# A change to a kernel

A Trainium2 kernel in raw Bass for eight cores. Each change is traced through the code before it is run; then its result is given, and at the end why.

## The inputs

The reference program's inputs, by name, type and shape, before any split over the cores:

~~~text
x: float32 [4, 256, 128]
ctx_768: float32 [4, 64, 96]
L0_xattn_ln1_g: float32 [128]
L0_xattn_ln1_b: float32 [128]
L0_xattn_ln2_g: float32 [128]
L0_xattn_ln2_b: float32 [128]
L0_xattn_ln3_g: float32 [128]
L0_xattn_ln3_b: float32 [128]
L0_xattn_sa_wq: float32 [128, 128]
L0_xattn_sa_bq: float32 [128]
L0_xattn_sa_wk: float32 [128, 128]
L0_xattn_sa_bk: float32 [128]
L0_xattn_sa_wv: float32 [128, 128]
L0_xattn_sa_bv: float32 [128]
L0_xattn_sa_wo: float32 [128, 128]
L0_xattn_sa_bo: float32 [128]
L0_xattn_ca_wq: float32 [128, 128]
L0_xattn_ca_bq: float32 [128]
L0_xattn_ca_wk: float32 [128, 96]
L0_xattn_ca_bk: float32 [128]
L0_xattn_ca_wv: float32 [128, 96]
L0_xattn_ca_bv: float32 [128]
L0_xattn_ca_wo: float32 [128, 128]
L0_xattn_ca_bo: float32 [128]
L0_xattn_mlp_w1: float32 [512, 128]
L0_xattn_mlp_b1: float32 [512]
L0_xattn_mlp_w2: float32 [128, 512]
L0_xattn_mlp_b2: float32 [128]
L1_xattn_Wq1: float32 [128, 1024]
L1_xattn_Wk1: float32 [128, 1024]
L1_xattn_Wv1: float32 [128, 1024]
L1_xattn_Wo1: float32 [1024, 128]
L1_xattn_bo1: float32 [128]
L1_xattn_Wq2: float32 [128, 1024]
L1_xattn_Wk2: float32 [96, 1024]
L1_xattn_Wv2: float32 [96, 1024]
L1_xattn_Wo2: float32 [1024, 128]
L1_xattn_bo2: float32 [128]
L1_xattn_Wp: float32 [128, 1024]
L1_xattn_bp: float32 [1024]
L1_xattn_Wf: float32 [512, 128]
L1_xattn_bf: float32 [128]
L1_xattn_g1: float32 [128]
L1_xattn_b1: float32 [128]
L1_xattn_g2: float32 [128]
L1_xattn_b2: float32 [128]
L1_xattn_g3: float32 [128]
L1_xattn_b3: float32 [128]
~~~

## The kernel

This version passes the check below. Parts that the changes do not touch are left out, as marked.

~~~python
from contextlib import ExitStack
import numpy as np
import concourse.mybir as mybir
F32 = mybir.dt.float32
F32R = mybir.dt.float32r
ACT = mybir.ActivationFunctionType
ALU = mybir.AluOpType
AX_X = mybir.AxisListType.X
P = 128
NCORES = 8
BATCH, TOK, D = 4, 256, 128
SHARES = NCORES // BATCH
QT = TOK // P
KEYS, CTX = 64, 96
H = 16
HD0, HD1 = 8, 64
HP = H // 2
NT0 = H // 4
FF = 512
FK = FF // P
EPS = 1e-5
SCALE0, SCALE1 = HD0 ** -0.5, HD1 ** -0.5
BANK = 512
RING = 7
ACT_ROWS = (0,)
WARM = 9
R = 32
V0C, V1C = HD0 + 1, HD1 + 1
PHASES = ["sa0", "ca0", "ff0", "sa1", "ca1", "ff1"]
def offsets(cols):
    out, at = {}, 0
    for name, n in cols.items():
        out[name] = at
        at += n
    return out, at
VEC_COLS = {"ident": P, **{f"g{n}": 1 for n in range(6)}, **{f"b{n}": 1 for n in range(6)},
            "bq": 1, "bk": 1, "bk_part": NT0, "part": NT0, "cbq": 1, "cbk": 1, "b1m": FK, "bp": 2 * FK,
            "mask": H, "bv": 1, "cbv": 1, "one_hot": NT0}
VEC_AT, VEC_N = offsets(VEC_COLS)
ROWS = ["bo0", "cbo0", "b2m", "bo1", "bo2", "bf"]
WA_AT, WA_N = offsets({"wq0": P, "wk0": P, "wv0": P})
WB_AT, WB_N = offsets({"wo0": P, "cwq0": P, "cwo0": P, "w1": FF, "w2": FF})
WC_AT, WC_N = offsets({"wq1": H * HD1, "wk1": H * HD1, "wv1": H * HD1})
WD_AT, WD_N = offsets({"wo1": H * HD1, "wo2": H * HD1, "wp": 2 * FF, "wf": FF})
ORDER = """
sa0: ln ln nm nm T pre: hot sa0: T pre: hot hot sa0: q0 k0 v0 v0 b0 b0 c0 b0 e0 b0 pv0 c0 b0 e0 b0 pv0 o0 c0 b0 pre: ck0 sa0: e0 b0 pv0 o0 c0 e0 pv0 o0 pre: cv1 sa0: o0 oT ca0: ln ln sa0: oT wo0 ca0: nm sa0: wo0 pre: ck1 ca0: up nm T pre: hot ca0: T up q0c q0c n0 n0 pre: qk ca0: x0 s0 a0 x0 pre: hot hot hot ca0: a0 pvc0 pre: hot ca0: pvc0 o0 o0 ff0: ln ca0: oT oT ff0: ln nm ca0: wo0 wo0 pre: g1 ff0: nm up T T w1 up w1 sa1: ln ff0: w1 sa1: ln nm nm ff0: w1 w2 pre: qk hot sa1: T T split split t1 t1 up v1 v1 b1 b1 t1 v1 t1 b1 mc v1 b1 c1 c1 c1 up c1 pv1 mc pv1 c1 c1 c1 c1 pv1 o1 pv1 o1 o1 wo1 ca1: ln sa1: o1 ca1: nm up sa1: wo1 wo1 wo1 pre: vw ca1: T s1 s1 pre: hot ca1: s1 nr nr s1 pT pre: hot hot ca1: pT nr pre: hot ca1: pvc1 nr pT pT ff1: ln ca1: pvc1 pvc1 pvc1 pre: hot hot ff1: nm up pre: hot hot hot ff1: T wp wp wp wp w2
"""
def schedule():
    out, counts, phase = [], {}, None
    for token in ORDER.split():
        if token.endswith(":"):
            phase = token[:-1]
            continue
        i = counts.get((token, phase), 0)
        counts[token, phase] = i + 1
        out.append((token, phase, i))
    return out
SCHEDULE = schedule()
NE = 9
EXPS = [(s, k) for s in SCHEDULE if s[0] in ("e0", "c1", "pT", "s0") for k in range({"e0": 4, "s0": 4}.get(s[0], 1))]
def reader(step):
    kind, ph, i = step
    return {"e0": ("pv0", ph, i), "c1": ("pv1", ph, i // 2), "pT": ("pvc1", ph, i), "s0": ("pvc0", ph, 1)}[kind]
assert all(SCHEDULE.index(("nm", ph, i)) < SCHEDULE.index((kind, ph, i)) for kind, ph, i in SCHEDULE if kind == "up")
assert all(SCHEDULE.index(reader(old[0])) < SCHEDULE.index(new[0]) for old, new in zip(EXPS, EXPS[NE:]))
assert SCHEDULE.index(("s0", "ca0", 0)) < SCHEDULE.index(("a0", "ca0", 0)) < SCHEDULE.index(("x0", "ca0", 1))
class Tally:
    def __init__(self, **incs):
        self.start, self.incs, n = {}, incs, 0
        for s in SCHEDULE:
            self.start[s] = n
            n += incs.get(s[0], 0)
    def at(self, step, k=None):
        return self.start[step] + (self.incs[step[0]] if k is None else k)
class Ring:
    def __init__(self, size, **uses):
        self.use, per_bank, n = {}, [0] * size, 0
        for s in SCHEDULE:
            for k in range(uses.get(s[0], 0)):
                per_bank[n % size] += 1
                self.use[s, k] = (n % size, per_bank[n % size])
                n += 1
            if s[0] == "hot":
                self.use[s, 0] = (n % size, per_bank[n % size] + 1)
def build(nc, x_in, ctx_in, wa_in, wb_in, wc_in, wd_in, kv0_in, kv1_in, vec_in, rows_in, out):
    ln_n = Tally(ln=3)
    rstd_n = Tally(ln=1)
    z_n = Tally(nm=1)
    hi_n = Tally(q0=1, k0=1, q0c=1, t1=1, wp=1)
    banks = Ring(RING, T=1, v0=1, q0=1, k0=1, b0=2, c0=4, pv0=1, o0=1, oT=1, wo0=1, ck0=1, ck1=1, cv1=1, g1=2, vw=2, q0c=1, mc=1,
                 pvc0=1, n0=2, x0=1, s0=4, w1=1, qk=2, t1=1, v1=1, b1=2, c1=1, pv1=1, o1=1, s1=1, pT=1, wp=1)
    s1_nth = {step: n for n, step in enumerate(s for s in SCHEDULE if s[0] == "s1")}
    slot_of = {(*s, k): n % NE for n, (s, k) in enumerate(EXPS)}
    ctx = ExitStack()
    with ctx:
        def sb(name, shape, dt=F32):
            return ctx.enter_context(nc.sbuf_tensor(name, shape, dt))
        def sem(name):
            return ctx.enter_context(nc.semaphore(name))
        wa, wb, wc, wd = sb("wa", [P, WA_N]), sb("wb", [P, WB_N]), sb("wc", [P, WC_N]), sb("wd", [P, WD_N])
        kv0, kv1 = sb("kv0", [CTX, 2 * D]), sb("kv1", [P, 3, H * HD1])
        vec, rows = sb("vec", [P, VEC_N]), sb("rows", [P, len(ROWS), D])
        ct = sb("ct", [CTX, 2, KEYS])
        identr = sb("identr", [P, P], F32R)
        select_row = sb("select_row", [P, NT0, P], F32R)
        x, xb, z = sb("x", [P, QT, D]), sb("xb", [P, QT, D]), sb("z", [P, QT, D])
        stats, mv, ve, rstd = sb("stats", [P, QT, 6]), sb("mv", [P, QT, 2]), sb("ve", [P, QT]), sb("rstd", [P, QT])
        minus_half = sb("minus_half", [P, 1])
        h = sb("h", [P, TOK])
        qf, qh, kf = sb("qf", [P, TOK]), sb("qh", [P, TOK], F32R), sb("kf", [P, TOK])
        kp, kph = sb("kp", [P, NT0, TOK]), sb("kph", [P, NT0, TOK], F32R)
        mx0 = sb("mx0", [P, QT, NT0, 4], F32R)
        v32 = sb("v32", [P, QT, H, R])
        sums0 = sb("sums0", [P, NT0, TOK])
        rden0 = sb("rden0", [P, 2, H])
        on0, onT0 = sb("on0", [P, QT, H, HD0]), sb("onT0", [P, TOK])
        kc, kx, kxh = sb("kc", [P, KEYS]), sb("kx", [P, H, KEYS]), sb("kxh", [P, H, KEYS], F32R)
        maskx = sb("maskx", [P, H, KEYS], F32R)
        mxc, augc = sb("mxc", [P, QT, H, HD0], F32R), sb("augc", [P, TOK], F32R)
        vb0 = sb("vb0", [P, HP, R])
        qc, qch = sb("qc", [P, TOK]), sb("qch", [P, TOK], F32R)
        kb1 = sb("kb1", [P, HP, P])
        g1 = sb("g1", [P, H * KEYS])
        vb1, vw = sb("vb1", [P, HP, P]), sb("vw", [P, HP, P])
        rsum, rrow = sb("rsum", [P, 4, 4]), sb("rrow", [P, 4, 4])
        mxq = sb("mxq", [P, 4, 4])
        less = kp
        pq = v32[:].rearrange("p t h r -> p (t h r)").rearrange("p (n c) -> p n c", n=NT0)
        wvh, wvl = sb("wvh", [P, H * HD1], F32R), sb("wvl", [P, H * HD1], F32R)
        hh, hl = sb("hh", [P, TOK], F32R), sb("hl", [P, TOK], F32R)
# ... lines 131 to 136 left out
        gT = sb("gT", [P, FK, TOK])
        onT1 = gT[:].rearrange("p k t -> p (k t)").rearrange("p (w q) -> p w q", w=HP)
        ge = sb("ge", [P, FK, P])
        blank = sb("blank", [P, BANK], F32R)
        unused = sb("unused", [P, 5])
        probs = sb("probs", [P, NE, BANK])
        bank = [ctx.enter_context(nc.psum_tensor(f"bank{i}", [P, BANK], F32)) for i in range(RING + 1)]
        sums = bank[RING]
        x_loaded, vec_loaded, rows_loaded = sem("x_loaded"), sem("vec_loaded"), sem("rows_loaded")
        wa_loaded = sem("wa_loaded")
        wb_loaded, wc_loaded, wd_loaded = sem("wb_loaded"), sem("wc_loaded"), sem("wd_loaded")
        ctx_loaded, kv1_loaded = sem("ctx_loaded"), sem("kv1_loaded")
        stored = sem("stored")
        bank_full = [sem(f"bank_full{i}") for i in range(RING)]
        bank_taken = [sem(f"bank_taken{i}") for i in range(RING)]
        sums_full = sem("sums_full")
        half_set, blank_zeroed = sem("half_set"), sem("blank_zeroed")
        ident_set = sem("ident_set")
        mx1_zeroed, kb1_zeroed = sem("mx1_zeroed"), sem("kb1_zeroed")
        v32_made, v65_made = sem("v32_made"), sem("v65_made")
        vb0_made, vb1_zeroed, select_row_set, kx_set = sem("vb0_made"), sem("vb1_zeroed"), sem("select_row_set"), sem("kx_set")
        kp_set, kph_set = sem("kp_set"), sem("kph_set")
        kc_set, mxc_zeroed, first_scores = sem("kc_set"), sem("mxc_zeroed"), sem("first_scores")
        ln_step, rstd_set, z_set = sem("ln_step"), sem("rstd_set"), sem("z_set")
        xb_set, x_set = sem("xb_set"), sem("x_set")
        hi_set, h_split, wv_split = sem("hi_set"), sem("h_split"), sem("wv_split")
        mxq_set, pq_set = sem("mxq_set"), sem("pq_set")
        first_probs = sem("first_probs")
        row_step, row_normed, last_row_normed = sem("row_step"), sem("row_normed"), sem("last_row_normed")
        norm_step = sem("norm_step")
        def v(name, i=0, n=1):
            at = VEC_AT[name] + i
            return vec[:, at:at + n]
        def w(name, a, b):
            tile, at = next((t, o) for t, o in ((wa, WA_AT), (wb, WB_AT), (wc, WC_AT), (wd, WD_AT)) if name in o)
            return tile[:, at[name] + a:at[name] + b]
        def spread(ap, n):
            return ap.unsqueeze(len(ap.shape)).broadcast_to([*ap.shape, n])
        def tile(t):
            return slice(t * P, (t + 1) * P)
        def taken(step, k=0):
            s, n = banks.use[step, k]
            return bank_taken[s], n
        def rows_at(i):
            return 2 * (i + 1) - sum(k <= i for k in ACT_ROWS)
        ident = v("ident", 0, P)
        own_tiles = {"sa0": QT, "ca0": QT, "ff0": QT, "sa1": 1, "ca1": 1, "ff1": 1}
# ... lines 184 to 187 left out
        def updated(ph, t):
            return taken(("wo0", ph, t)) if ph in ("sa0", "ca0") else (x_set, x_nth[ph, t])
        block = ctx.enter_context(nc.Block())
        @block.sync
        def _(sp):
# ... lines 193 to 201 left out
            sp.dma_start(wd[:], wd_in).then_inc(wd_loaded, 16)
            sp.wait_ge(*updated("ff1", 0))
            sp.dma_start(out, x[:, 0, :]).then_inc(stored, 16)
            sp.wait_ge(stored, 16)
        @block.tensor
        def _(pe):
            def free(step, k=0):
                s, n = banks.use[step, k]
                if n > 1:
                    pe.wait_ge(bank_taken[s], n - 1)
                return bank[s], bank_full[s]
            def three(dst, a, b, start=True, stop=True):
                for n, (p, q) in enumerate(((0, 0), (0, 1), (1, 0))):
                    ins = pe.matmul(dst, a[p], b[q], start=start and n == 0, stop=stop and n == 2)
                return ins
            def residual(ph, t, dst):
                pe.wait_ge(xb_set, xb_nth[ph, t])
                pe.matmul(dst, ident, xb[:, t, :], start=t == 0 or ph in ("sa0", "ca0"), stop=False, skip_group_check=True)
# ... lines 220 to 223 left out
            for step in SCHEDULE:
                kind, ph, i = step
                if kind == "T":
                    pe.wait_ge(z_set, z_n.at(("nm", ph, i)))
                    ps, full = free(step)
                    pe.transpose(ps[:, 0:P], z[:, i, :], ident).then_inc(full, 1)
                elif kind in ("q0", "k0"):
# ... lines 231 to 233 left out
                    pe.matmul(ps[:, 0:TOK], w("w" + kind, 0, P), h[:], start=True, stop=True).then_inc(full, 1)
                elif kind == "v0":
                    pe.wait_ge(*taken(("T", ph, QT - 1)))
                    pe.wait_ge(wa_loaded, 16)
                    ps, full = free(step)
                    pe.matmul(ps[:, 0:D], h[:, tile(i)], w("wv0", 0, D), start=True, stop=True).then_inc(full, 1)
                elif kind == "b0":
                    n, half = divmod(i, 2)
                    pe.wait_ge(hi_set, max(hi_n.at(("q0", ph, 0)), hi_n.at(("k0", ph, 0))))
                    if n:
                        pe.wait_ge(kph_set, n)
                    two = [free(step, k) for k in range(2)]
                    for q in range(QT):
                        for g, (ps, full) in enumerate(two):
                            r = R * (2 * half + g)
                            ins = pe.matmul(ps[:, q * TOK:(q + 1) * TOK], qh[r:r + R, tile(q)], kph[r:r + R, n, :],
                                            start=True, stop=True, tile_position=(r, 0))
                            if q == QT - 1:
                                ins.then_inc(full, 1)
                elif kind == "c0":
                    pe.wait_ge(*taken(("q0", ph, 0)))
                    pe.wait_ge(kp_set, i + 1)
                    four = [free(step, g) for g in range(4)]
                    for k in range(QT):
                        for g, (ps, _) in enumerate(four):
                            r = slice(R * g, R * g + R)
                            pe.matmul(ps[:, k * TOK:(k + 1) * TOK], kp[r, i, tile(k)], qf[r, :], start=k == 0, stop=False,
                                      tile_position=(R * g, 0), skip_group_check=True)
                elif kind == "e0":
                    if i == 0:
                        pe.wait_ge(ident_set, 1)
                    for g in range(4):
                        pe.wait_ge(*taken(("b0", ph, 2 * i + g // 2), g % 2))
                        b, _ = banks.use[("c0", ph, i), g]
                        for q in range(QT):
                            ins = pe.matmul(bank[b][:].rearrange("p (k q) -> p k q", k=QT)[:, :, tile(q)],
                                            mx0[:, q, i, g:g + 1].broadcast_to([P, P]),
                                            identr[:].unsqueeze(1).broadcast_to([P, QT, P]), start=False, stop=True, skip_group_check=True)
                        ins.then_inc(bank_full[b], 1)
                elif kind == "pv0":
                    pe.wait_ge(*taken(("c0", ph, i), 3))
                    if i == 0:
                        pe.wait_ge(*taken(("v0", ph, QT - 1)))
                    ps, full = free(step)
                    for k in range(QT):
                        for g in range(4):
                            slot = slot_of["e0", ph, i, g]
                            ins = pe.matmul(ps[R * g:R * g + R, 0:TOK], v32[:, k, 4 * g + i, :], probs[:, slot, k * TOK:(k + 1) * TOK],
                                            start=k == 0, stop=k == QT - 1, tile_position=(0, R * g))
                    ins.then_inc(full, 1)
                elif kind == "pvc0":
                    pe.wait_ge(*taken(("s0", ph, 0), 3) if i else (first_probs, 1))
                    pe.wait_ge(*taken(("ck0", "pre", 0)))
                    ps, full = free(step)
                    for half in range(2):
                        for pp in range(4):
                            pair = 4 * half + pp
                            at = pair % 2 * TOK + i * P
                            ins = pe.matmul(ps[R * pp:R * pp + R, tile(half)], vb0[:, pair, :], probs[:, slot_of["s0", ph, 0, pair // 2], at:at + P],
                                            start=True, stop=True, tile_position=(0, R * pp))
                    ins.then_inc(full, 1)
                elif kind == "o0":
                    pe.wait_ge(*taken(("pv0" if ph == "sa0" else "pvc0", ph, i)))
                    ps, full = free(step)
                    for q in range(QT):
                        ins = pe.transpose(ps[:, tile(q)], sums0[:, i, tile(q)], ident)
                    ins.then_inc(full, 1)
                elif kind == "oT":
                    pe.wait_ge(*taken(("o0", ph, NT0 - 1 if ph == "sa0" else i)))
                    ps, full = free(step)
                    pe.transpose(ps[:, 0:P], on0[:, i].rearrange("p h d -> p (h d)"), ident).then_inc(full, 1)
                elif kind == "wo0":
                    ps, full = free(step)
                    residual(ph, i, ps[:, 0:D])
                    pe.wait_ge(*taken(("oT", ph, i)))
                    pe.wait_ge(wb_loaded, 16)
                    pe.matmul(ps[:, 0:D], onT0[:, tile(i)], w("wo0" if ph == "sa0" else "cwo0", 0, D), start=False, stop=True,
                              skip_group_check=True).then_inc(full, 1)
                elif kind == "ck0":
                    pe.wait_ge(ctx_loaded, 48)
# ... lines 314 to 330 left out
                elif kind == "vw":
                    pe.wait_ge(*taken(("cv1", "pre", 0)))
                    pe.wait_ge(wd_loaded, 16)
                    for k in range(2):
# ... lines 335 to 339 left out
                elif kind == "g1":
                    pe.wait_ge(*taken(("ck1", "pre", 0)))
                    for k in range(2):
                        ps, full = free(step, k)
# ... lines 344 to 350 left out
                elif kind == "n0":
                    pe.wait_ge(hi_set, hi_n.at(("q0c", ph, i)))
                    pe.wait_ge(kx_set, 3)
                    for k in range(2):
                        ps, full = free(step, k)
                        pe.matmul(ps[:], qch[:, tile(i)], kxh[:].rearrange("p h k -> p (h k)")[:, k * BANK:(k + 1) * BANK], start=True, stop=True).then_inc(full, 1)
                elif kind == "s0":
                    pe.wait_ge(*taken(("q0c", ph, QT - 1)))
                    four = [free(step, g) for g in range(4)]
                    for j in range(2):
# ... lines 361 to 364 left out
                elif kind == "x0":
                    pe.wait_ge(*taken(("n0", ph, i), 1))
                    ps, full = free(step)
                    pe.matmul(ps[:, 0:P], mxc[:, i].rearrange("p h d -> p (h d)"), identr[:], start=True, stop=True).then_inc(full, 1)
                elif kind == "a0":
                    pe.wait_ge(*taken(("x0", ph, i)))
                    for j in range(2):
                        for g in range(4):
# ... lines 373 to 377 left out
                            if j == 1:
                                ins.then_inc(bank_full[b] if i == QT - 1 else first_scores, 1)
                elif kind == "mc":
                    pe.wait_ge(*taken(("b1", ph, 2 * i + 1), 1))
                    ps, full = free(step)
                    for n in range(4):
                        ins = pe.matmul(ps[:, tile(n)], mx1[:, i, n, :], identr[:], start=True, stop=True)
                    ins.then_inc(full, 1)
                elif kind == "s1":
                    ps, full = free(step)
                    pe.wait_ge(*taken(("T", ph, 0)))
                    pe.wait_ge(*taken(("g1", "pre", 0), i // 2))
                    pe.matmul(ps[:, 0:TOK], h[:, 0:P], g1[:, i * TOK:(i + 1) * TOK], start=True, stop=True).then_inc(full, 1)
                elif kind == "pT":
                    n = s1_nth["s1", ph, i]
# ... lines 393 to 401 left out
                elif kind == "w1":
                    pe.wait_ge(*taken(("T", ph, QT - 1)))
                    ps, full = free(step)
                    pe.matmul(ps[:, 0:TOK], w("w1", i * P, i * P + P), h[:], start=True, stop=True).then_inc(full, 1)
                elif kind == "w2":
                    tiles, name, source = (QT, "w2", "w1") if ph == "ff0" else (1, "wf", "wp")
# ... lines 408 to 425 left out
                elif kind == "t1":
                    pe.wait_ge(*taken(("T", ph, 0)))
                    pe.wait_ge(*taken(("qk", "pre", i // 2), 1))
                    ps, full = free(step)
                    for n in range(4):
                        ins = pe.matmul(ps[:, tile(n)], wqk[:, 4 * i + n, :], h[:, 0:P], start=True, stop=True)
                    ins.then_inc(full, 1)
                elif kind == "v1":
# ... lines 434 to 436 left out
                    ps, full = free(step)
                    three(ps[:], [a[:, tile(t)] for a in (hh, hl)], [a[:, half * BANK:(half + 1) * BANK] for a in (wvh, wvl)]).then_inc(full, 1)
                elif kind == "b1":
                    pe.wait_ge(hi_set, hi_n.at(("t1", ph, i)))
                    pe.wait_ge(h_split, 2 * QT)
                    for k in range(2):
# ... lines 443 to 446 left out
                elif kind == "c1":
                    n, t = divmod(i, QT)
                    pe.wait_ge(select_row_set, 1)
                    pe.wait_ge(*taken(("t1", ph, n)))
                    pe.wait_ge(*taken(("mc", ph, n // 2)))
                    ps, full = free(step)
                    three(ps[:], (hh[:, tile(t)], hl[:, tile(t)]), [a[:, 4 * n:4 * n + 4, :].rearrange("p n q -> p (n q)") for a in (th, tl)], stop=False)
                    pe.matmul(ps[:], select_row[:, n, :], aug1[:, n // 2, :], start=False, stop=True).then_inc(full, 1)
                elif kind == "pv1":
                    ps, full = free(step)
                    pe.wait_ge(*taken(("c1", ph, 2 * i + 1)))
                    if i == 0:
                        pe.wait_ge(*taken(("v1", ph, 3)))
                    for n in range(4):
                        for t in range(QT):
                            ins = pe.matmul(ps[:, n * V1C:(n + 1) * V1C], probs[:, slot_of["c1", ph, QT * i + t, 0], tile(n)], v65[:, t, 4 * i + n, :],
                                            start=t == 0, stop=t == QT - 1)
                    ins.then_inc(full, 1)
                elif kind == "pvc1":
                    if i == 0:
                        residual(ph, 0, sums[:, 0:D])
                    pe.wait_ge(*taken(("pT", ph, i)))
                    pe.wait_ge(*taken(("vw", "pre", 0), i // 2))
                    for pp in range(2):
                        ins = pe.matmul(sums[:, 0:D], probs[:, slot_of["pT", ph, i, 0], tile(pp)], vw[:, 2 * i + pp, :], start=False, stop=i == 3 and pp == 1,
# ... lines 472 to 474 left out
                elif kind == "o1":
                    pe.wait_ge(*taken(("pv1", ph, i)))
                    ps, full = free(step)
                    for pp in range(2):
                        ins = pe.transpose(ps[:, tile(pp)], on1[:, 4 * i + 2 * pp:4 * i + 2 * pp + 2, :].rearrange("p h d -> p (h d)"), ident)
                    ins.then_inc(full, 1)
                elif kind == "wo1":
                    if i == 0:
                        pe.wait_ge(*updated("ff0", QT - 1))
                        residual(ph, 0, sums[:, 0:D])
                    pe.wait_ge(*taken(("o1", ph, i)))
                    pe.wait_ge(wd_loaded, 16)
                    for k in (2 * i, 2 * i + 1):
# ... lines 488 to 496 left out
                        ins = pe.matmul(ps[:, tile(n)], w("wp", a, a + P), h[:, 0:P], start=True, stop=True)
                    ins.then_inc(full, 1)
        @block.scalar
        def _(act):
            def filled(step, k=0):
                s, n = banks.use[step, k]
                act.wait_ge(bank_full[s], n)
                return bank[s], bank_taken[s]
            def load_table(func, n):
                act.activation(unused[:, n:n + 1], unused[:, 4:5], func)
            act.dma_start(vec[:], vec_in).then_inc(vec_loaded, 16)
            act.wait_ge(half_set, 2)
            load_table(ACT.Exp, 0)
            act.wait_ge(vec_loaded, 16)
            act.activation(identr[:], ident, ACT.Copy).then_inc(ident_set, 1)
            for step in SCHEDULE:
                kind, ph, i = step
                if kind == "v0":
                    ps, done = filled(step)
                    act.wait_ge(v32_made, 2)
                    act.activation(v32[:, i, :, 0:HD0], ps[:, 0:D].rearrange("p (h d) -> p h d", h=H), ACT.Copy).then_inc(done, 1)
                elif kind == "q0":
                    ps, _ = filled(step)
                    act.activation(qh[:], ps[:, 0:TOK], ACT.Identity, bias=v("bq")).then_inc(hi_set, 1)
                elif kind == "k0":
                    ps, done = filled(step)
                    act.activation(kph[:, 0, :], ps[:, 0:TOK], ACT.Identity, bias=v("bk_part"), scale=v("part")).then_inc(hi_set, 1)
                    act.activation(kf[:], ps[:, 0:TOK], ACT.Identity, bias=v("bk")).then_inc(done, 1)
                elif kind == "e0":
                    for g in range(4):
                        ps, done = filled(("c0", ph, i), g)
                        act.activation(probs[:, slot_of[(*step, g)], :], ps[:], ACT.Exp, scale=SCALE0).then_inc(done, 1)
                elif kind == "c1":
                    ps, done = filled(step)
                    act.activation(probs[:, slot_of[(*step, 0)], :], ps[:], ACT.Exp, scale=SCALE1).then_inc(done, 1)
                elif kind == "s1":
                    n = s1_nth[step]
                    if i in ACT_ROWS:
                        ps, done = filled(step)
                        act.wait_ge(mxq_set, n + 1)
                        for g in range(4):
                            keys = slice(g * KEYS, (g + 1) * KEYS)
                            ins = act.activation(pq[:, n, keys], ps[:, keys], ACT.Exp, bias=mxq[:, n, g:g + 1], accum_out=rsum[:, i, g:g + 1])
                        ins.then_inc(done, 1)
                        continue
                    act.wait_ge(*taken(step))
                    act.activation(pq[:, n, :], less[:, n, :], ACT.Exp).then_inc(pq_set, 1)
                elif kind == "x0":
                    ps, done = filled(step)
                    act.activation(augc[:, tile(i)], ps[:, 0:P], ACT.Copy).then_inc(done, 1)
                elif kind == "a0":
                    for g in range(4):
# ... lines 549 to 553 left out
                        src, dst = (t.rearrange("p (j q) -> p j q", j=2)[:, :, tile(i)] for t in (bank[s][:], probs[:, slot_of["s0", ph, 0, g], :]))
# ... lines 555 to 559 left out
                elif kind == "pT":
                    ps, done = filled(step)
                    act.activation(probs[:, slot_of[(*step, 0)], 0:TOK], ps[:, 0:TOK], ACT.Copy).then_inc(done, 1)
                    if (ph, i) == ("ca1", 3):
                        load_table(ACT.Gelu, 2)
                elif kind in ("pv0", "pvc0"):
                    ps, done = filled(step)
                    act.activation(sums0[:, i, :], ps[:, 0:TOK], ACT.Copy).then_inc(done, 1)
                elif kind == "oT":
                    ps, done = filled(step)
                    act.activation(onT0[:, tile(i)], ps[:, 0:P], ACT.Identity, bias=v("bv" if ph == "sa0" else "cbv")).then_inc(done, 1)
                    if (ph, i) == ("ca0", QT - 1):
                        load_table(ACT.Gelu, 1)
                elif kind == "o1":
                    ps, done = filled(step)
                    act.activation(onT1[:, 2 * i:2 * i + 2, :].rearrange("p w q -> p (w q)"), ps[:, 0:2 * P], ACT.Copy).then_inc(done, 1)
                elif kind == "ck0":
                    ps, done = filled(step)
# ... lines 578 to 580 left out
                    act.activation(vb0[0:KEYS, :, 0:HD0], val[0:KEYS, :, 0, :], ACT.Copy)
                    act.activation(vb0[KEYS:P, :, V0C:V0C + HD0], val[KEYS:P, :, 1, :], ACT.Copy).then_inc(done, 1)
                elif kind == "ck1":
                    act.wait_ge(kb1_zeroed, 1)
                    ps, done = filled(step)
                    src = ps[:].rearrange("p (w k) -> p w k", w=HP)
                    act.activation(kb1[0:KEYS, :, 0:KEYS], src[0:KEYS], ACT.Copy)
                    act.activation(kb1[KEYS:P, :, KEYS:P], src[KEYS:P], ACT.Copy).then_inc(done, 1)
                elif kind == "cv1":
                    act.wait_ge(vb1_zeroed, 1)
                    ps, done = filled(step)
                    src = ps[:].rearrange("p (w k) -> p w k", w=HP)
                    act.activation(vb1[0:KEYS, :, 0:KEYS], src[0:KEYS], ACT.Copy)
                    act.activation(vb1[KEYS:P, :, KEYS:P], src[KEYS:P], ACT.Copy).then_inc(done, 1)
                elif kind in ("g1", "vw"):
                    dst = g1[:] if kind == "g1" else vw[:].rearrange("p w d -> p (w d)")
                    for k in range(2):
                        ps, done = filled(step, k)
                        act.activation(dst[:, k * BANK:(k + 1) * BANK], ps[:], ACT.Copy, scale=SCALE1 if kind == "g1" else 1.0).then_inc(done, 1)
                elif kind == "q0c":
                    ps, _ = filled(step)
# ... lines 602 to 604 left out
                elif kind == "mc":
                    ps, done = filled(step)
                    act.activation(aug1[:, i, :], ps[:], ACT.Copy).then_inc(done, 1)
                elif kind == "w1":
                    ps, done = filled(step)
# ... lines 610 to 612 left out
                elif kind == "qk":
                    for g in range(2):
                        ps, done = filled(step, g)
                        dst = wqk[:, 8 * i:8 * i + 8, :].rearrange("p (n g) d -> p n g d", g=2)[:, :, g, :]
                        act.activation(dst, ps[:].rearrange("p (n d) -> p n d", n=4), ACT.Copy).then_inc(done, 1)
                elif kind == "t1":
                    ps, _ = filled(step)
                    act.activation(th[:, 4 * i:4 * i + 4, :].rearrange("p n q -> p (n q)"), ps[:], ACT.Copy).then_inc(hi_set, 1)
                elif kind == "v1":
                    t, half = divmod(i, 2)
                    ps, done = filled(step)
                    act.wait_ge(v65_made, 1)
                    act.activation(v65[:, t, half * HP:(half + 1) * HP, 0:HD1], ps[:].rearrange("p (h d) -> p h d", h=HP), ACT.Copy).then_inc(done, 1)
                elif kind == "wp":
                    ps, _ = filled(step)
                    act.activation(ge[:, i, :], ps[:, P:2 * P], ACT.Gelu, bias=v("bp", FK + i)).then_inc(hi_set, 1)
        @block.vector
        def _(dve):
            def filled(step, k=0):
                s, n = banks.use[step, k]
                dve.wait_ge(bank_full[s], n)
                return bank[s], bank_taken[s]
            def residual(ph, t):
                if ph == "sa0":
                    dve.wait_ge(x_loaded, 16)
                    return x[:, t, :]
                before = PHASES[PHASES.index(ph) - 1]
                if before in ("sa0", "ca0"):
                    return filled(("wo0", before, t))[0][:, 0:D]
                dve.wait_ge(sums_full, sums_nth[before])
                return sums[:, tile(t)]
            normed = 0
            def normalise(dst, values, sums, inverse, width):
                nonlocal normed
                dve.reciprocal(inverse, sums).then_inc(norm_step, 1)
                normed += 1
                dve.wait_ge(norm_step, normed)
                return dve.tensor_tensor(dst, values, spread(inverse, width), ALU.mult)
            dve.memset(blank[:].bitcast(F32), 0.0).then_inc(blank_zeroed, 1)
            for step in SCHEDULE:
                kind, ph, i = step
                if kind == "ln":
                    dve.bn_stats(stats[:, i, :], residual(ph, i)).then_inc(ln_step, 1)
                    dve.wait_ge(ln_step, ln_n.at(step, 1))
                    dve.bn_aggr(mv[:, i, :], stats[:, i, :]).then_inc(ln_step, 1)
                    dve.wait_ge(ln_step, ln_n.at(step, 2))
                    dve.tensor_scalar(ve[:, i:i + 1], mv[:, i, 1:2], EPS, None, ALU.add).then_inc(ln_step, 1)
                elif kind == "nm":
                    dve.wait_ge(rstd_set, rstd_n.at(("ln", ph, i)))
                    dve.tensor_scalar(z[:, i, :], residual(ph, i), mv[:, i, 0:1], rstd[:, i:i + 1], ALU.subtract, ALU.mult).then_inc(z_set, 1)
                elif kind == "q0":
                    ps, done = filled(step)
                    dve.wait_ge(hi_set, hi_n.at(step))
                    dve.tensor_scalar(qf[:], ps[:, 0:TOK], v("bq"), None, ALU.add).then_inc(done, 1)
                elif kind == "b0":
                    n, half = divmod(i, 2)
                    for g in range(2):
                        ps, done = filled(step, g)
                        dve.tensor_reduce(mx0[:, :, n, 2 * half + g], ps[:].rearrange("p (q k) -> p q k", q=QT), AX_X, ALU.max,
                                          negate=True).then_inc(done, 1)
                elif kind == "o0":
                    ps, done = filled(step)
                    if ph == "sa0":
                        o = ps[:, 0:TOK].rearrange("p (q g c) -> p q g c", q=QT, g=4)
                        dst, inverse = on0[:].rearrange("p t (g j) d -> p t g j d", j=NT0)[:, :, :, i, :], rden0[:, i % 2, 0:8].rearrange("p (q g) -> p q g", q=QT)
                        normalise(dst, o[..., 0:HD0], o[..., HD0], inverse, HD0).then_inc(done, 1)
                    else:
                        o = ps[:, 0:TOK].rearrange("p (n c) -> p n c", c=R)[:, :, 0:2 * V0C].rearrange("p n (g c) -> p n g c", g=2)
                        dst = on0[:, i].rearrange("p (w g) d -> p w g d", g=2)
                        normalise(dst, o[..., 0:HD0], o[..., HD0], rden0[:, i].rearrange("p (w g) -> p w g", g=2), HD0).then_inc(done, 1)
                elif kind == "up":
                    before = PHASES[PHASES.index(ph) - 1]
                    dve.tensor_copy(x[:, i, :], residual(ph, i)).then_inc(updated(before, i)[0], 1)
                elif kind == "w2" and ph == "ff1":
                    dve.wait_ge(sums_full, sums_nth[ph])
                    dve.tensor_copy(x[:, 0, :], sums[:, 0:D]).then_inc(x_set, 1)
                elif kind == "T":
# ... lines 690 to 692 left out
                elif kind == "n0":
                    dve.wait_ge(mxc_zeroed, 1)
                    for k in range(2):
                        ps, done = filled(step, k)
                        dve.tensor_reduce(mxc[:, i, k * HP:(k + 1) * HP, 0], ps[:].rearrange("p (h k) -> p h k", h=HP), AX_X, ALU.max, negate=True).then_inc(done, 1)
                elif kind == "s1":
                    n = s1_nth[step]
                    ps, done = filled(step)
                    src = ps[:, 0:TOK].rearrange("p (h k) -> p h k", h=4)
                    if i in ACT_ROWS:
                        dve.tensor_reduce(mxq[:, n, :], src, AX_X, ALU.max, negate=True).then_inc(mxq_set, 1)
                        continue
                    dve.tensor_reduce(mxq[:, n, :], src, AX_X, ALU.max).then_inc(mxq_set, 1)
                    dve.wait_ge(mxq_set, n + 1)
                    dve.tensor_tensor(less[:, n, :].rearrange("p (h k) -> p h k", h=4), src, spread(mxq[:, n, :], KEYS), ALU.subtract).then_inc(done, 1)
                elif kind == "nr":
                    n = s1_nth["s1", ph, i]
                    p = pq[:, n, :].rearrange("p (h k) -> p h k", h=4)
                    if i in ACT_ROWS:
                        dve.wait_ge(*taken(("s1", ph, i)))
                    else:
                        dve.wait_ge(pq_set, n + 1 - sum(k < i for k in ACT_ROWS))
                        dve.tensor_reduce(rsum[:, i, :], p, AX_X, ALU.add).then_inc(row_step, 1)
                        dve.wait_ge(row_step, rows_at(i) - 1)
                    dve.reciprocal(rrow[:, i, :], rsum[:, i, :]).then_inc(row_step, 1)
# ... lines 718 to 720 left out
                elif kind == "b1":
                    dve.wait_ge(mx1_zeroed, 1)
                    for g in range(2):
                        ps, done = filled(step, g)
# ... lines 725 to 745 left out
        def _(pool):
            def pow_of(ph, i):
                pool.wait_ge(ln_step, ln_n.at(("ln", ph, i)))
                pool.tensor_tensor(rstd[:, i:i + 1], ve[:, i:i + 1], minus_half[:], ALU.pow).then_inc(rstd_set, 1)
            def add_bias(ph, t):
                if ph == "sa0":
                    pool.wait_ge(rows_loaded, 16)
                else:
                    pool.wait_ge(*updated(PHASES[PHASES.index(ph) - 1], t))
                pool.tensor_tensor(xb[:, t, :], x[:, t, :], rows[:, PHASES.index(ph), :], ALU.add).then_inc(xb_set, 1)
# ... lines 756 to 762 left out
            for ph in PHASES:
                for i in range(1 if ph in ("ca1", "ff1") else QT):
                    pow_of(ph, i)
                if ph == "sa0":
                    pool.wait_ge(vec_loaded, 16)
                    pool.wait_ge(*taken(("k0", ph, 0)))
                    for n in range(NT0):
                        pool.tensor_tensor(kp[:, n, :], kf[:], spread(v("part", n)[:, 0], TOK), ALU.mult).then_inc(kp_set, 1)
# ... lines 771 to 775 left out
                    for g in range(2):
                        r = slice(64 * g, 64 * g + 64)
                        pool.memset(vb0[r, :, g * V0C + HD0:(g + 1) * V0C], 1.0).then_inc(vb0_made, 1)
                        pool.wait_ge(vb0_made, 2 + g)
                    pool.memset(kb1[:], 0.0).then_inc(kb1_zeroed, 1)
                    pool.memset(vb1[:], 0.0).then_inc(vb1_zeroed, 1)
                    pool.memset(mx1[:].bitcast(F32), 0.0).then_inc(mx1_zeroed, 1)
                    pool.memset(v65[:, :, :, HD1:V1C], 1.0).then_inc(v65_made, 1)
                for t in range(own_tiles[ph]):
                    add_bias(ph, t)
                if ph == "sa0":
                    pool.tensor_copy(select_row[:], spread(v("one_hot", 0, NT0), P)).then_inc(select_row_set, 1)
                    mask = spread(v("mask", 0, H), KEYS)
                    pool.tensor_copy(maskx[:], mask).then_inc(kx_set, 1)
                    pool.wait_ge(kc_set, 1)
                    pool.tensor_tensor(kx[:], kc[:].unsqueeze(1).broadcast_to([P, H, KEYS]), mask, ALU.mult).then_inc(kx_set, 1)
                    pool.wait_ge(kx_set, 2)
                    pool.tensor_copy(kxh[:], kx[:]).then_inc(kx_set, 1)
# ... lines 794 to 803 left out
def kernel(**inputs):
# ... lines 805 to 807 left out
    def turned(name):
        return a[name].T
    def by_rows(m):
        n = m.shape[0] // P
        return m.reshape(n, P, -1).transpose(1, 0, 2).reshape(P, -1)
    def cols(name):
        return a[name].reshape(-1, P).T
    def joined(*parts):
        return np.ascontiguousarray(np.concatenate(parts, axis=1).astype(np.float32, copy=False))
# ... lines 817 to 847 left out
    t = {k: nc.dram_tensor(k, m.shape, F32, kind="ExternalInput").ap() for k, m in maps[0].items()}
    out = nc.dram_tensor("out", (P, D), F32, kind="ExternalOutput").ap()
# ... lines 850 to 853 left out
~~~

## The check

Each version is built for the chip and then run in the instruction-level simulator with its race detector on. The run must end, and the outputs must be finite and agree with the reference within bounds. A version can fail by a data race, a semaphore race, a deadlock, NaN or inf, wrong values, a read of memory that it has not written, or a refusal by the build. The simulator fills memory that was never written with NaN and refuses most reads of bytes that still belong to an earlier tile.

## Change 1, to the kernel above

~~~diff
--- before.py
+++ after.py
@@ -43,7 +43,7 @@
 WC_AT, WC_N = offsets({"wq1": H * HD1, "wk1": H * HD1, "wv1": H * HD1})
 WD_AT, WD_N = offsets({"wo1": H * HD1, "wo2": H * HD1, "wp": 2 * FF, "wf": FF})
 ORDER = """
-sa0: ln ln nm nm T pre: hot sa0: T pre: hot hot sa0: q0 k0 v0 v0 b0 b0 c0 b0 e0 b0 pv0 c0 b0 e0 b0 pv0 o0 c0 b0 pre: ck0 sa0: e0 b0 pv0 o0 c0 e0 pv0 o0 pre: cv1 sa0: o0 oT ca0: ln ln sa0: oT wo0 ca0: nm sa0: wo0 pre: ck1 ca0: up nm T pre: hot ca0: T up q0c q0c n0 n0 pre: qk ca0: x0 s0 a0 x0 pre: hot hot hot ca0: a0 pvc0 pre: hot ca0: pvc0 o0 o0 ff0: ln ca0: oT oT ff0: ln nm ca0: wo0 wo0 pre: g1 ff0: nm up T T w1 up w1 sa1: ln ff0: w1 sa1: ln nm nm ff0: w1 w2 pre: qk hot sa1: T T split split t1 t1 up v1 v1 b1 b1 t1 v1 t1 b1 mc v1 b1 c1 c1 c1 up c1 pv1 mc pv1 c1 c1 c1 c1 pv1 o1 pv1 o1 o1 wo1 ca1: ln sa1: o1 ca1: nm up sa1: wo1 wo1 wo1 pre: vw ca1: T s1 s1 pre: hot ca1: s1 nr nr s1 pT pre: hot hot ca1: pT nr pre: hot ca1: pvc1 nr pT pT ff1: ln ca1: pvc1 pvc1 pvc1 pre: hot hot ff1: nm up pre: hot hot hot ff1: T wp wp wp wp w2
+sa0: ln ln nm nm T pre: hot sa0: T pre: hot hot sa0: q0 k0 v0 v0 b0 b0 m0 c0 e0 pv0 o0 b0 b0 m0 c0 e0 pv0 o0 b0 b0 m0 c0 e0 pv0 o0 pre: ck0 sa0: b0 b0 m0 c0 e0 pv0 o0 pre: cv1 sa0: oT ca0: ln ln sa0: oT wo0 ca0: nm sa0: wo0 pre: ck1 ca0: up nm T pre: hot ca0: T up q0c q0c n0 n0 pre: qk ca0: x0 s0 a0 x0 pre: hot hot hot ca0: a0 pvc0 pre: hot ca0: pvc0 o0 o0 ff0: ln ca0: oT oT ff0: ln nm ca0: wo0 wo0 pre: g1 ff0: nm up T T w1 up w1 sa1: ln ff0: w1 sa1: ln nm nm ff0: w1 w2 pre: qk hot sa1: T T split split t1 t1 up v1 v1 b1 b1 t1 v1 t1 b1 mc v1 b1 c1 c1 c1 up c1 pv1 mc pv1 c1 c1 c1 c1 pv1 o1 pv1 o1 o1 wo1 ca1: ln sa1: o1 ca1: nm up sa1: wo1 wo1 wo1 pre: vw ca1: T s1 s1 pre: hot ca1: s1 nr nr s1 pT pre: hot hot ca1: pT nr pre: hot ca1: pvc1 nr pT pT ff1: ln ca1: pvc1 pvc1 pvc1 pre: hot hot ff1: nm up pre: hot hot hot ff1: T wp wp wp wp w2
 """
 def schedule():
     out, counts, phase = [], {}, None
@@ -87,7 +87,7 @@
     rstd_n = Tally(ln=1)
     z_n = Tally(nm=1)
     hi_n = Tally(q0=1, k0=1, q0c=1, t1=1, wp=1)
-    banks = Ring(RING, T=1, v0=1, q0=1, k0=1, b0=2, c0=4, pv0=1, o0=1, oT=1, wo0=1, ck0=1, ck1=1, cv1=1, g1=2, vw=2, q0c=1, mc=1,
+    banks = Ring(RING, T=1, v0=1, q0=1, k0=1, b0=2, m0=1, c0=4, pv0=1, o0=1, oT=1, wo0=1, ck0=1, ck1=1, cv1=1, g1=2, vw=2, q0c=1, mc=1,
                  pvc0=1, n0=2, x0=1, s0=4, w1=1, qk=2, t1=1, v1=1, b1=2, c1=1, pv1=1, o1=1, s1=1, pT=1, wp=1)
     s1_nth = {step: n for n, step in enumerate(s for s in SCHEDULE if s[0] == "s1")}
     slot_of = {(*s, k): n % NE for n, (s, k) in enumerate(EXPS)}
@@ -109,7 +109,8 @@
         h = sb("h", [P, TOK])
         qf, qh, kf = sb("qf", [P, TOK]), sb("qh", [P, TOK], F32R), sb("kf", [P, TOK])
         kp, kph = sb("kp", [P, NT0, TOK]), sb("kph", [P, NT0, TOK], F32R)
-        mx0 = sb("mx0", [P, QT, NT0, 4], F32R)
+        mx0 = sb("mx0", [P, QT, NT0, P], F32R)
+        ones, aug0 = sb("ones", [P, P], F32R), sb("aug0", [P, NT0, TOK], F32R)
         v32 = sb("v32", [P, QT, H, R])
         sums0 = sb("sums0", [P, NT0, TOK])
         rden0 = sb("rden0", [P, 2, H])
@@ -152,7 +153,8 @@
         sums_full = sem("sums_full")
         half_set, blank_zeroed = sem("half_set"), sem("blank_zeroed")
         ident_set = sem("ident_set")
-        mx1_zeroed, kb1_zeroed = sem("mx1_zeroed"), sem("kb1_zeroed")
+        ones_set = sem("ones_set")
+        mx0_zeroed, mx1_zeroed, kb1_zeroed = sem("mx0_zeroed"), sem("mx1_zeroed"), sem("kb1_zeroed")
         v32_made, v65_made = sem("v32_made"), sem("v65_made")
         vb0_made, vb1_zeroed, select_row_set, kx_set = sem("vb0_made"), sem("vb1_zeroed"), sem("select_row_set"), sem("kx_set")
         kp_set, kph_set = sem("kp_set"), sem("kph_set")
@@ -250,6 +252,14 @@
                                             start=True, stop=True, tile_position=(r, 0))
                             if q == QT - 1:
                                 ins.then_inc(full, 1)
+                elif kind == "m0":
+                    pe.wait_ge(*taken(("b0", ph, 2 * i + 1), 1))
+                    if i == 0:
+                        pe.wait_ge(ident_set, 1)
+                    ps, full = free(step)
+                    for q in range(QT):
+                        ins = pe.matmul(ps[:, tile(q)], mx0[:, q, i, :], identr[:], start=True, stop=True)
+                    ins.then_inc(full, 1)
                 elif kind == "c0":
                     pe.wait_ge(*taken(("q0", ph, 0)))
                     pe.wait_ge(kp_set, i + 1)
@@ -260,16 +270,17 @@
                             pe.matmul(ps[:, k * TOK:(k + 1) * TOK], kp[r, i, tile(k)], qf[r, :], start=k == 0, stop=False,
                                       tile_position=(R * g, 0), skip_group_check=True)
                 elif kind == "e0":
+                    pe.wait_ge(*taken(("m0", ph, i)))
                     if i == 0:
-                        pe.wait_ge(ident_set, 1)
-                    for g in range(4):
-                        pe.wait_ge(*taken(("b0", ph, 2 * i + g // 2), g % 2))
-                        b, _ = banks.use[("c0", ph, i), g]
-                        for q in range(QT):
-                            ins = pe.matmul(bank[b][:].rearrange("p (k q) -> p k q", k=QT)[:, :, tile(q)],
-                                            mx0[:, q, i, g:g + 1].broadcast_to([P, P]),
-                                            identr[:].unsqueeze(1).broadcast_to([P, QT, P]), start=False, stop=True, skip_group_check=True)
-                        ins.then_inc(bank_full[b], 1)
+                        pe.wait_ge(ones_set, 1)
+                    for k in range(QT):
+                        for g in range(4):
+                            r = slice(R * g, R * g + R)
+                            b, _ = banks.use[("c0", ph, i), g]
+                            ins = pe.matmul(bank[b][:, k * TOK:(k + 1) * TOK], ones[r, :], aug0[r, i, :], start=False, stop=True,
+                                            tile_position=(R * g, 0), skip_group_check=True)
+                            if k == QT - 1:
+                                ins.then_inc(bank_full[b], 1)
                 elif kind == "pv0":
                     pe.wait_ge(*taken(("c0", ph, i), 3))
                     if i == 0:
@@ -522,6 +533,9 @@
                     ps, done = filled(step)
                     act.activation(kph[:, 0, :], ps[:, 0:TOK], ACT.Identity, bias=v("bk_part"), scale=v("part")).then_inc(hi_set, 1)
                     act.activation(kf[:], ps[:, 0:TOK], ACT.Identity, bias=v("bk")).then_inc(done, 1)
+                elif kind == "m0":
+                    ps, done = filled(step)
+                    act.activation(aug0[:, i, :], ps[:, 0:TOK], ACT.Copy).then_inc(done, 1)
                 elif kind == "e0":
                     for g in range(4):
                         ps, done = filled(("c0", ph, i), g)
@@ -649,6 +663,8 @@
                 dve.wait_ge(norm_step, normed)
                 return dve.tensor_tensor(dst, values, spread(inverse, width), ALU.mult)
             dve.memset(blank[:].bitcast(F32), 0.0).then_inc(blank_zeroed, 1)
+            dve.memset(mx0[:].bitcast(F32), 0.0).then_inc(mx0_zeroed, 1)
+            dve.memset(ones[:].bitcast(F32), 1.0).then_inc(ones_set, 1)
             for step in SCHEDULE:
                 kind, ph, i = step
                 if kind == "ln":
@@ -665,10 +681,12 @@
                     dve.wait_ge(hi_set, hi_n.at(step))
                     dve.tensor_scalar(qf[:], ps[:, 0:TOK], v("bq"), None, ALU.add).then_inc(done, 1)
                 elif kind == "b0":
+                    if i == 0:
+                        dve.wait_ge(mx0_zeroed, 1)
                     n, half = divmod(i, 2)
                     for g in range(2):
                         ps, done = filled(step, g)
-                        dve.tensor_reduce(mx0[:, :, n, 2 * half + g], ps[:].rearrange("p (q k) -> p q k", q=QT), AX_X, ALU.max,
+                        dve.tensor_reduce(mx0[:, :, n, R * (2 * half + g)], ps[:].rearrange("p (q k) -> p q k", q=QT), AX_X, ALU.max,
                                           negate=True).then_inc(done, 1)
                 elif kind == "o0":
                     ps, done = filled(step)
~~~

### Trace

1. Hunks in order.
 - ORDER: the sa0 stretch is re-sequenced into four rounds `b0 b0 m0 c0 e0 pv0 o0`. `ck0` now sits before round 3, and `cv1` follows it.
 - Ring: `m0=1` adds four bank uses, so later bank numbers shift by 4 mod 7.
 - Buffers: mx0 becomes [P,2,4,128] F32R. `ones` [P,P] and `aug0` [P,4,256] are new.
 - Semaphores: `ones_set` and `mx0_zeroed` are new.
 - PE: there is a new `m0` branch. `e0` is rewritten to use ones/aug0 in row tiles, dropping four b0 waits and moving the ident_set wait.
 - ACT: `m0` copies PSUM into aug0.
 - DVE: two memsets at the start, a wait before the first b0, and output column `R * (2 * half + g)`.

2. Schedule counts. sa0 holds b0 ×8, m0 ×4, c0 ×4, e0 ×4, pv0 ×4, o0 ×4, oT ×2 and wo0 ×2. With b0's n taken from `divmod(i, 2)`, no index exceeds NT0-1 or QT-1. The asserts on `up`, and on s0/a0/x0, concern unchanged stretches.

3. Probs slots: does some e0 overwrite a slot before its pv0? EXPS begins with sixteen e0 entries. Entry 9 (e0_2, k=1) reuses slot 0 of e0_0, whose reader pv0_0 precedes e0_2. Entry 15 (e0_3, k=3) reuses slot 6 of e0_1, read by pv0_1. The s0 entries 16..19 reuse entries 7..10, read by pv0_1 and pv0_2. At run time ACT e0_2 waits `bank_full` increments that PE issues after pv0_0, and the Trainium skill's TensorE page says matmuls complete in program order. That gives the order.

4. Banks by hand.
 - T 0, T 1, q0 2, k0 3, v0 4, v0 5, b0_0 6,0, b0_1 1,2, m0_0 3, c0_0 4,5,6,0, pv0_0 1, o0_0 2.
 - Round 1: b0_2 3,4, b0_3 5,6, m0_1 0, c0_1 1,2,3,4, pv0_1 5, o0_1 6.
 - Round 2: b0_4 0,1, b0_5 2,3, m0_2 4, c0_2 5,6,0,1, pv0_2 2, o0_2 3.
 - Then ck0 4, b0_6 5,6, b0_7 0,1, m0_3 2, c0_3 3,4,5,6, pv0_3 0, o0_3 1.
 
 No c0 group overlaps its own m0. Each c0 bank stays held until the e0 exps. Nothing is allocated between c0 and e0.

5. Could the engines wait in a circle? In round 0, PE m0 waits for DVE's last b0 reduction. PE c0 waits for banks 4,5 (v0, ACT) and 6,0 (b0_0, DVE). PE e0 waits for ACT's m0 take. ACT runs m0 then e0, and `filled(("c0", ph, i), g)` needs PE e0, which follows m0's take. PE pv0 waits for `taken(("c0", ph, i), 3)`, ACT copies it, PE o0 transposes, and DVE normalises. In round 1, b0_2 needs bank 3 (m0_0, taken) and bank 4 (c0_0 g=0, taken by ACT e0), plus `kph_set` 1. The lines producing kph are left out, but on the printed lines Pool's kp loop waits only for `vec_loaded` and `taken(("k0", ph, 0))`. In round 3, m0_3 needs bank 2 from pv0_2, already copied. In the four rounds every wait among PE, ACT and DVE points backwards in SCHEDULE or to the same step, and all three engines follow SCHEDULE.

6. ck0's ACT part has lines left out; vb0 memsets run on Pool after kp and before any phase bias addition. Their printed waits, such as `pool.wait_ge(vb0_made, 2 + g)`, refer to Pool's own increments. Moving ck0 relative to b0 closes no cycle on the printed lines.

7. mx0 bytes: m0 reads all 128 columns, so who writes the other 124? `dve.memset(mx0[:].bitcast(F32), 0.0)` covers [P,2,4,128]. DVE waits mx0_zeroed before b0_0, so the reductions land later. PE's m0_i waits `taken(("b0", ph, 2 * i + 1), 1)`, the last of four reductions. Are the earlier three also ordered? The skill's PSUM page gives VectorE a strict FIFO queue, and the DRAIN description keeps the next op from starting until the pipe empties, so they are complete. The destination is [P, QT] with a step of 512 elements, matching a [P,2] reduction. The dtype F32R is unchanged.

8. Bank count semantics: does `bank_taken` mix increments? For bank 3: k0 take 1 (ACT), m0_0 take 2 (ACT), b0_2 g=0 take 3 (DVE). PE b0_2 waits 2 before writing, so DVE's take cannot come before ACT's. For bank 0: T 1, b0_0 2, c0_0 3, m0_1 4. PE waits n-1 at each use through `free`. These are ordered.

9. m0 arithmetic. `ps[:, tile(q)]` = mx0[:, q, i, :].T @ I, so partition 32g holds the negated row maxima for queries of tile q and the rest hold zero. Two start matmuls share a bank: q=1's start clears bits, not q=0's data, and nothing accumulates later, so the values stay. The output covers 256 of 512 columns, and ACT reads exactly `ps[:, 0:TOK]` into aug0[:, i, :].

10. e0 arithmetic. For group g, `ones[r, :]` is [32,128] and `aug0[r, i, :]` is [32,256]. The sum over 32 partitions is the one nonzero row, so each key row receives -max(query). c0 writes keys on partitions and queries in the columns of k*TOK, and e0 adds to `k * TOK:(k + 1) * TOK` for both k. b0 used rows R*(2*half+g) and writes column R*(2*half+g), so the groups agree.

11. Accumulation bits. c0 k=0 has start=True and clears its bank; k=1 with start False overwrites clear bits and sets them. e0 with start=False adds on set bits in all four quadrants, since M=128. Are different row tiles ever in one bank? c0 g and e0 g both use tile_position (R*g, 0) and the same bank, while different g use different banks. Between c0 and e0 of one round the forbidden row-tile sharing therefore does not arise. The earlier full-array addition is gone, leaving row tiles matched more closely.

12. Operands. identr's first reader is now m0_0, which waits ident_set. `ones` is waited at e0_0 through ones_set, DVE being the only writer. aug0[i] is written by ACT, and PE waits on m0's take. F32R copies by ACT follow from an F32R destination. The 1.0 and 0.0 memsets through bitcast are exact at any reduced mantissa. All row slices start at 0/32/64/96.

13. Removed waits. e0 formerly waited each b0 take; m0 waits for the final one, and e0 waits for m0. ident_set moved earlier. No other reader of mx0 is printed.

14. Space. Growth is 4096-32 + 512 + 4096 = 8672 bytes. The printed buffers come to about 151 KB. The left-out ones (th, tl, wqk, mx1, aug1, v65, on1), whose shapes are inferred from use, add about 45 KB. That makes about 196 KB before and 205 KB after, against about 208 KiB. It appears to fit, but the total is not fully formable.

15. Reused buffers. rden0 half i%2 is rewritten two o0 steps later, after the `norm_step` wait of the o0 between. sums0 is rewritten by pvc0 after PE's o0_3. pq over v32 and less over kp are written in ca1 steps, long after pv0_3 and c0_3. The later banks are shifted uniformly, so ring distances after `cv1` stay as they were. A hot before round 0 takes the same next bank as before.

16. Weighing: no fault is found. The riskiest access is e0's row-tiled addition onto c0's banks, closed by `pe.wait_ge(*taken(("m0", ph, i)))` and by the per-group bank with matching tile_position. Remaining doubt lies in SBUF space and the left-out lines. The forecast is that the version passes.

Verdict before the run: it passes the check (chance of passing: 88 in 100).

### Result

The version passed the check.

## Why change 1 passed

A near version deadlocked:

~~~text
DeadlockException: Deadlock detected!
simulate(): machine quiescent with 61 timeline(s) still parked — deadlock:
  core 0 I-1215: parked on SemWait { wait: SyncWait { sync_type: semaphore, id: 114, ant_name: Some("bank_full4"), wait_mode: sem_ge_imm, wait_value: Some(6), wait_reg: None }, receive_overhead_ns: 7 }
  core 0 I-1502: parked on SemWait { wait: SyncWait { sync_type: semaphore, id: 143, ant_name: Some("ln_step"), wait_mode: sem_ge_imm, wait_value: Some(9), wait_reg: None }, receive_overhead_ns: 35 }
[cut]
~~~

From that version to this one:

~~~diff
--- before.py
+++ after.py
@@ -44,5 +44,5 @@
 WD_AT, WD_N = offsets({"wo1": H * HD1, "wo2": H * HD1, "wp": 2 * FF, "wf": FF})
 ORDER = """
-sa0: ln ln nm nm T pre: hot sa0: T pre: hot hot sa0: q0 k0 v0 v0 b0 b0 c0 b0 m0 e0 b0 pv0 c0 b0 m0 e0 b0 pv0 o0 c0 b0 pre: ck0 sa0: m0 e0 b0 pv0 o0 c0 m0 e0 pv0 o0 pre: cv1 sa0: o0 oT ca0: ln ln sa0: oT wo0 ca0: nm sa0: wo0 pre: ck1 ca0: up nm T pre: hot ca0: T up q0c q0c n0 n0 pre: qk ca0: x0 s0 a0 x0 pre: hot hot hot ca0: a0 pvc0 pre: hot ca0: pvc0 o0 o0 ff0: ln ca0: oT oT ff0: ln nm ca0: wo0 wo0 pre: g1 ff0: nm up T T w1 up w1 sa1: ln ff0: w1 sa1: ln nm nm ff0: w1 w2 pre: qk hot sa1: T T split split t1 t1 up v1 v1 b1 b1 t1 v1 t1 b1 mc v1 b1 c1 c1 c1 up c1 pv1 mc pv1 c1 c1 c1 c1 pv1 o1 pv1 o1 o1 wo1 ca1: ln sa1: o1 ca1: nm up sa1: wo1 wo1 wo1 pre: vw ca1: T s1 s1 pre: hot ca1: s1 nr nr s1 pT pre: hot hot ca1: pT nr pre: hot ca1: pvc1 nr pT pT ff1: ln ca1: pvc1 pvc1 pvc1 pre: hot hot ff1: nm up pre: hot hot hot ff1: T wp wp wp wp w2
+sa0: ln ln nm nm T pre: hot sa0: T pre: hot hot sa0: q0 k0 v0 v0 b0 b0 m0 c0 e0 pv0 o0 b0 b0 m0 c0 e0 pv0 o0 b0 b0 m0 c0 e0 pv0 o0 pre: ck0 sa0: b0 b0 m0 c0 e0 pv0 o0 pre: cv1 sa0: oT ca0: ln ln sa0: oT wo0 ca0: nm sa0: wo0 pre: ck1 ca0: up nm T pre: hot ca0: T up q0c q0c n0 n0 pre: qk ca0: x0 s0 a0 x0 pre: hot hot hot ca0: a0 pvc0 pre: hot ca0: pvc0 o0 o0 ff0: ln ca0: oT oT ff0: ln nm ca0: wo0 wo0 pre: g1 ff0: nm up T T w1 up w1 sa1: ln ff0: w1 sa1: ln nm nm ff0: w1 w2 pre: qk hot sa1: T T split split t1 t1 up v1 v1 b1 b1 t1 v1 t1 b1 mc v1 b1 c1 c1 c1 up c1 pv1 mc pv1 c1 c1 c1 c1 pv1 o1 pv1 o1 o1 wo1 ca1: ln sa1: o1 ca1: nm up sa1: wo1 wo1 wo1 pre: vw ca1: T s1 s1 pre: hot ca1: s1 nr nr s1 pT pre: hot hot ca1: pT nr pre: hot ca1: pvc1 nr pT pT ff1: ln ca1: pvc1 pvc1 pvc1 pre: hot hot ff1: nm up pre: hot hot hot ff1: T wp wp wp wp w2
 """
 def schedule():
~~~

The easiest place to break is the ring of `RING = 7` banks. A `c0` step claims four banks, and ACT takes them only in the matching `e0`. Any bank claimed between the two must fit in the remaining three.

The passing `ORDER` runs `b0 b0 m0 c0 e0` in every round. `m0` claims its bank before `c0`, and nothing is claimed between `c0` and `e0`.

The near version differs only in `ORDER`. Its third round reads `c0 b0 pre: ck0 sa0: m0 e0`, which is 4 + 2 + 1 + 1 = 8 claims. Counted by hand, `c0` 2 gets banks 3, 4, 5, 6, `b0` 6 gets 0, 1, `ck0` gets 2, and `m0` 2 gets 3 again. In `free`, PE waits for that bank's take. ACT makes the take in `e0` 2, after `filled`, whose increment PE issues only after `m0` 2. The circle closes. Rounds 0 and 1 claim 4 + 2 + 1 = 7 and fit.

The message agrees. The sixth use of bank 4 is `b0` 7's first half, so `bank_full4` at 6 is likely DVE waiting for it. `ln_step` at 9 is Pool's first ca0 `pow_of`. Both are downstream; the printed lines do not show PE's own wait. The rule comes from the code.

The trace in hindsight. Step 4 decided it, with its bank list and "Nothing is allocated between c0 and e0". Step 5 followed the bank waits of the sa0 rounds correctly.

Step 7 is false in saying DRAIN "keeps the next op from starting until the pipe empties". The Trainium skill's VectorE page adds that an op which is not held starts earlier, and that DRAIN is no data-visibility fence. The wait on the last `b0` take remains, and the detector reported nothing.

Step 14 is false in "4096-32" and "8672 bytes". The old `mx0` held 32 elements, or 128 bytes, so growth is 4096 - 128 + 512 + 4096 = 8576.

Steps 5, 6 and 14 rested partly on left-out lines. The pass settles the space doubt and those waits in the simulator. No run on a chip is shown.

To carry over. When a step that claims a ring bank is added or moved, count every claim from the first bank of a group taken late (here `c0`) up to and including the last one before its take (`e0`). More than the ring size makes the engine wait for a take that its own later step must enable.
